# A change to a kernel

A Trainium2 kernel in raw Bass. Each change is traced through the code before it is run; then its result is given, and at the end why.

## The inputs

The reference program's inputs, by name, type and shape:

~~~text
x: float32 [4, 256, 256]
ctx_512: float32 [4, 256, 64]
g_xattn: float32 [1]
g_ffn: float32 [1]
L0_xattn_W0: float32 [8, 64, 32]
L0_xattn_a_self0: float32 [8, 32]
L0_xattn_a_neigh0: float32 [8, 32]
L0_xattn_b0: float32 [8, 32]
L0_xattn_W1: float32 [8, 256, 32]
L0_xattn_a_self1: float32 [8, 32]
L0_xattn_a_neigh1: float32 [8, 32]
L0_xattn_b1: float32 [8, 32]
L0_ffn_Wg1: float32 [8, 256]
L0_ffn_Wg2: float32 [8, 8]
L0_ffn_Wup: float32 [8, 128, 256]
L0_ffn_bup: float32 [8, 128]
L0_ffn_Wdown: float32 [8, 256, 128]
L0_ffn_bdown: float32 [8, 256]
~~~

## The kernel

This version passes the check below. Parts that the changes do not touch are left out, as marked.

~~~python
from contextlib import ExitStack
import numpy as np
import concourse.bass as bass
from concourse import mybir
ALU = mybir.AluOpType
ACT = mybir.ActivationFunctionType
AX = mybir.AxisListType
F32 = mybir.dt.float32
F32R = mybir.dt.float32r
BF16 = mybir.dt.bfloat16
I32 = mybir.dt.int32
U32 = mybir.dt.uint32
P = 128
B, N, D = 4, 256, 256
FIN = 64
H, FO = 8, 32
E, HE = 8, 128
T = B * N
NT = T // P
C = N // P
STEPS = B * E
WARM_MMS = 12
FILL_MMS = 2
PICK_LAG = 8
DOWN_LAG = PICK_LAG + 3
# ... lines 26 to 44 stand in the diff
EPS = 1e-5
MASK = 1e10
LRELU = 0.2
PK_B0, PK_GATE, PK_BUP, PK_WG1, PK_WG2 = 0, 2, 4, 12, 28
PK = PK_WG2 + E * E
def build(nc, x, ctx_t, w0, small, w1, bias_2, b0_r, b1_r, wup, wdown, bdown_2, check_w, avec, out):
    with ExitStack() as stack:
        def sb(name, shape, dt=F32):
            return stack.enter_context(nc.sbuf_tensor(name, shape, dt))
        def sem(name):
            return stack.enter_context(nc.semaphore(name))
# ... lines 56 to 81 left out
        expert_no = sb("expert_no", [P, E])
# ... lines 83 to 95 left out
        xa = sb("xa", [P, NT, D])
# ... lines 97 to 114 left out
        rstd = sb("rstd", [P, NT])
        shift = sb("shift", [P, NT])
        xn = sb("xn", [P, NT, D])
        xt_hi, xt_lo = sb("xt_hi", [P, B, C, N], F32R), sb("xt_lo", [P, B, C, N], F32R)
        gate_in = sb("gate_in", [P, NT, E])
        gate_h = sb("gate_h", [P, NT, E])
        gate_prod = sb("gate_prod", [P, C, E, E])
        logits = sb("logits", [P, NT, E])
        ltop = sb("ltop", [P, NT, 8])
        lidx = sb("lidx", [P, NT, 8], U32)
# ... lines 125 to 132 stand in the diff
        score_parts = sb("score_parts", [P, NT, 4, 32])
        score_t = sb("score_t", [P, B, N], F32R)
        score_rows = sb("score_rows", [P, B - FIRST_SPREAD, N])
        score_bc = sb("score_bc", [P, B - FIRST_SPREAD, E, N])
        score_hbm = {b: nc.dram_tensor(f"score_hbm{b}", [1, E * N], F32) for b in range(FIRST_SPREAD, B)}
        act_sb = sb("act_sb", [P, SILU_SLOTS, N])
        hid = sb("hid", [P, 2, N])
        hid_hi, hid_lo = sb("hid_hi", [P, HID_SLOTS, N], F32R), sb("hid_lo", [P, HID_SLOTS, N], F32R)
        out_sb = sb("out_sb", [P, NT, D])
        pick_f = out_sb[:, 0:E * P // D, :].rearrange("k a (b n) -> k (a b) n", n=P)
# ... lines 143 to 148 left out
        mask, a01_bc, a23_bc, b_bc = slots(xn[:])
# ... lines 150 to 166 left out
        x_in = [sem(f"x_in{b}") for b in range(B)]
        ctx_ld, ctx2_ld, w0_ld, small_ld, w1_ld, bias_ld, wup_ld, wdown_ld, bdown_ld, check_ld = (
            sem(n) for n in ("ctx_ld", "ctx2_ld", "w0_ld", "small_ld", "w1_ld", "bias_ld", "wup_ld", "wdown_ld", "bdown_ld", "check_ld"))
        warm_rdy, warm_mm = sem("warm_rdy"), sem("warm_mm")
        raw_zero, ident_bf_rdy, ident_rdy, pick_raw, pick_rdy, consts_rdy, ones_r_rdy, gates_rdy, bias_zero, bdown_zero, score_zero, ctx_ones = (
            sem(n) for n in ("raw_zero", "ident_bf_rdy", "ident_rdy", "pick_raw", "pick_rdy", "consts_rdy", "ones_r_rdy",
                             "gates_rdy", "bias_zero", "bdown_zero", "score_zero", "ctx_ones"))
        wup_hi_rdy, wup_lo_rdy, wup_lo3_rdy = sem("wup_hi_rdy"), sem("wup_lo_rdy"), sem("wup_lo3_rdy")
        wdown_hi_rdy, wdown_lo_rdy, bdown_hi_rdy, bdown_rdy, wg1_hi_rdy, wg1_lo_rdy, bias_hi_rdy, bias_rdy = (
            sem(n) for n in ("wdown_hi_rdy", "wdown_lo_rdy", "bdown_hi_rdy", "bdown_rdy", "wg1_hi_rdy", "wg1_lo_rdy",
                             "bias_hi_rdy", "bias_rdy"))
        top_rdy, onehot_rdy, onehot2_rdy, turn_mm, onehot_t_rdy, twice_mm, source0_rdy, source_rdy, leader_rdy = (
            sem(n) for n in ("top_rdy", "onehot_rdy", "onehot2_rdy", "turn_mm", "onehot_t_rdy", "twice_mm",
                             "source0_rdy", "source_rdy", "leader_rdy"))
        leader_st, leader2_ld, z_st, rows_ld = ({b: sem(f"{n}{b}") for b in range(FIRST_PICKED, B)}
                                                for n in ("leader_st", "leader2_ld", "z_st", "rows_ld"))
        feat0_mm, neg0_rdy, exp0_rdy, h1_rdy = (sem(n) for n in ("feat0_mm", "neg0_rdy", "exp0_rdy", "h1_rdy"))
        feat1_mm, neg1_rdy, exp1_rdy, z_rdy, gather_mm, xa_rdy = (
            sem(n) for n in ("feat1_mm", "neg1_rdy", "exp1_rdy", "z_rdy", "gather_mm", "xa_rdy"))
        peaks_part, peaks_rdy, peaks_mm, peak_max_rdy, peak_diag_rdy, peaks_all_mm, peaks_all_rdy = (
            sem(n) for n in ("peaks_part", "peaks_rdy", "peaks_mm", "peak_max_rdy", "peak_diag_rdy", "peaks_all_mm",
                             "peaks_all_rdy"))
        check_step, xsq_rdy, flag_step, good_rdy, good_mm, flag_rdy = (
            sem(n) for n in ("check_step", "xsq_rdy", "flag_step", "good_rdy", "good_mm", "flag_rdy"))
        stat_rdy, mv_rdy, veps_rdy, rstd_rdy, shift_rdy, xn_rdy, xn2_rdy, xt_mm, xt_hi_rdy, xt_lo_rdy = (
            sem(n) for n in ("stat_rdy", "mv_rdy", "veps_rdy", "rstd_rdy", "shift_rdy", "xn_rdy", "xn2_rdy", "xt_mm",
                             "xt_hi_rdy", "xt_lo_rdy"))
# ... lines 194 to 200 stand in the diff
                             "stored"))
        g_bc_ld, g_graph_ld, g_stat, g_mv, g_vec, g_sqrt, g_feat_mm, g_feat, g_diag, g_row_mm, g_max, g_exp = (
            sem(n) for n in ("g_bc_ld", "g_graph_ld", "g_stat", "g_mv", "g_vec", "g_sqrt", "g_feat_mm", "g_feat", "g_diag",
                             "g_row_mm", "g_max", "g_exp"))
        g_alpha, g_alpha_mm, g_alpha_t, g_out_mm, g_z, g_neg, g_zexp, g_h, g_h_mm, g_h_t, g_xa = (
            sem(n) for n in ("g_alpha", "g_alpha_mm", "g_alpha_t", "g_out_mm", "g_z", "g_neg", "g_zexp", "g_h", "g_h_mm",
                             "g_h_t", "g_xa"))
        block = stack.enter_context(nc.Block())
        VEC_HEAD = 5
# ... lines 210 to 216 stand in the diff
            return slice(C * b, C * b + C)
        def act_out(n):
            return act_sb[:, n % SILU_SLOTS, :]
        def score_marks(run, b):
            return 2 * (run * B + b + 1) + run * (B - FIRST_SPREAD) + max(0, b + 1 - FIRST_SPREAD)
        def down_sums(b, t):
            return bank[:, XT, 0:D] if (b, t) == (B - 1, 1) else bank[:, DOWN[b % 2], t * D:(t + 1) * D]
        def turned_bank():
            return bank[:, TURN, 0:N].bitcast(BF16).rearrange("p (c n) -> p c n", c=C)
        def up_bank(n):
# ... lines 227 to 240 left out
        def _(sp):
# ... lines 242 to 269 left out
            def score_out(run, b):
                k = b - FIRST_SPREAD
                sp.wait_ge(score_rows_rdy, run * (B - FIRST_SPREAD) + k + 1)
# ... lines 273 to 275 left out
                sp.dma_start(score_bc[:, k, :, :].rearrange("p e n -> p (e n)"),
                             score_hbm[b][:].broadcast_to([P, E * N])).then_inc(score_bc_ld[b], 16)
# ... lines 278 to 288 left out
            def general():
                sp.dma_start(b_bc[:, 0, :], b0_r.broadcast_to([P, H * FO])).then_inc(g_bc_ld, 16)
                sp.dma_start(b_bc[:, 1, :], b1_r.broadcast_to([P, H * FO])).then_inc(g_bc_ld, 16)
                for k in range(4):
                    sp.dma_start(a_bc[k][:, 0, :], avec[k].rearrange("h o -> (h o)").rearrange("(a n) -> a n", a=1)
                                 .broadcast_to([P, H * FO])).then_inc(g_bc_ld, 16)
# ... lines 295 to 301 left out
        def row_power(pool, run, b):
            nb = run * B + b
            pool.wait_ge(veps_rdy, 2 * nb + 2)
            nc.gpsimd.tensor_tensor(rstd[:, pair(b)], veps[:, pair(b)], powers[:, 0:C], ALU.pow).then_inc(rstd_rdy, 1)
            pool.wait_ge(rstd_rdy, nb + 1)
            nc.gpsimd.tensor_tensor(shift[:, pair(b)], nmean[:, pair(b)], rstd[:, pair(b)], ALU.mult).then_inc(shift_rdy, 1)
        def scores(pool, run, b):
            nb = run * B + b
            r = pair(b)
            done = [(run * (B - 1) + b - 1) * SCORE_STEPS]
            last = done[0] + SCORE_STEPS
            def link(ins, chained=True):
                done[0] += 1
# ... lines 315 to 330 stand in the diff
            if nb == 1:
                pool.wait_ge(score_zero, 1)
            if b >= FIRST_SPREAD:
                nc.gpsimd.tensor_copy(score_parts[:, r, ROW_PART, 0:E], score[:, r, :]).then_inc(score_rdy, 1)
            hi, whole = (v.rearrange("p t (a e) -> p t a e", a=1).broadcast_to([P, C, 2, E])
                         for v in (score_hi[:, r, :].bitcast(F32), score[:, r, :]))
            nc.gpsimd.tensor_copy(score_parts[:, r, 0:2, 0:E], hi).then_inc(score_rdy, 1)
            nc.gpsimd.tensor_tensor(score_parts[:, r, 0:2, E:2 * E], whole, hi,
                                    ALU.subtract).then_inc(score_rdy, 1)
            assert done[0] == last
        @block.gpsimd
        def _(pool):
# ... lines 343 to 356 left out
            nc.gpsimd.iota(expert_no[:], pattern=[[1, E]], base=0, channel_multiplier=0,
# ... lines 358 to 362 left out
            def rows_onehot(b):
                for t in range(C * b, C * b + C):
                    pool.wait_ge(top_rdy, t + 1)
                    nc.gpsimd.tensor_scalar(onehot[:, t, :], x_sb[:, t, :], top[:, t, 0:1], None,
                                            ALU.is_equal).then_inc(onehot2_rdy, 1)
# ... lines 368 to 394 left out
            row_power(pool, 0, 0)
# ... lines 396 to 400 left out
            row_power(pool, 0, 1)
            fetch(2)
            fetch(3)
            row_power(pool, 0, 2)
            scores(pool, 0, 1)
            done = [0]
            def link(ins):
                done[0] += 1
                ins.then_inc(check_step, 1)
                pool.wait_ge(check_step, done[0])
            def tt(o, a, b, op):
                link(nc.gpsimd.tensor_tensor(o, a, b, op))
            def ts(o, a, *rest):
                link(nc.gpsimd.tensor_scalar(o, a, *rest))
            def check_bound():
# ... lines 416 to 418 left out
                tt(feat0, cmax, c0, ALU.mult)
                tt(a0, as0, an0, ALU.add)
                tt(a1, as1, an1, ALU.add)
                tt(l1, feat0, b0max, ALU.add)
                ts(l1, l1, 1.0, None, ALU.max)
                tt(l1, l1, c1, ALU.mult)
                tt(l1, l1, a1, ALU.mult)
                tt(l0, feat0, a0, ALU.mult)
                tt(total, l0, l1, ALU.add)
                ts(margin, total, 3.0 / MASK, 200.0 / MASK + 2e-6, ALU.mult, ALU.add)
            def check_rows():
                pool.wait_ge(xsq_rdy, NT)
                ts(rms[:], xsq[:], 1.0 / D, EPS, ALU.mult, ALU.add)
                tt(rms[:], rms[:], powers[:, NT:2 * NT], ALU.pow)
                tt(lead[:], top[:, :, 0], top[:, :, 1], ALU.subtract)
                ts(size[:], top[:, :, 0], -1.0, 0.0, ALU.mult, ALU.max)
                ts(good[:], top[:, :, 0], 0.0, None, ALU.max)
                tt(size[:], size[:], good[:], ALU.add)
                tt(size[:], size[:], rms[:], ALU.add)
                ts(size[:], size[:], 2e-6, None, ALU.mult)
            def check_lead():
                ts(need[:], rms[:], bound[:, 6:7], None, ALU.mult)
                tt(need[:], need[:], size[:], ALU.add)
                tt(lead[:], lead[:], need[:], ALU.subtract)
                nc.gpsimd.tensor_scalar(good[:], lead[:], 0.0, None, ALU.is_gt).then_inc(good_rdy, 1)
            scores(pool, 0, 2)
            row_power(pool, 0, 3)
            scores(pool, 0, 3)
            check_rows()
            check_bound()
            check_lead()
            def general():
                for b in range(B):
                    row_power(pool, 1, b)
                for b in range(1, B):
                    scores(pool, 1, b)
            on_general(pool, general)
# ... lines 456 to 466 stand in the diff
        def act_diff(act, run, b):
            act.wait_ge(ldiff_rdy, run * B + b + 1)
            nc.scalar.activation(lth[:, pair(b)], ldiff[:, pair(b)], ACT.Tanh, scale=0.5).then_inc(lth_rdy, 1)
        def act_scores(act, run, b):
            act.wait_ge(score_mm, run * B + b + 1)
            if b >= FIRST_SPREAD:
                nc.scalar.copy(score_rows[ROW_AT:ROW_AT + E, b - FIRST_SPREAD, :],
                               bank[ROW_AT:ROW_AT + E, ROUTE, 0:N]).then_inc(score_rows_rdy, 1)
            nc.scalar.copy(score_t[:, b, :], bank[:, ROUTE, 0:N]).then_inc(score_t_rdy, 1)
        def act_silu(act, run, k):
            n = run * STEPS + k
# ... lines 478 to 480 left out
            nc.scalar.activation(act_out(n), bank[:, up_bank(n), 0:N], ACT.Silu,
                                 bias=bup_sb[:, k % E:k % E + 1]).then_inc(silu_rdy, 1)
        def act_hid(act, run, k):
            n = run * STEPS + k
            act.wait_ge(hid_rdy, n + 1)
            if n >= HID_SLOTS:
                act.wait_ge(down_mm, n - HID_SLOTS + 1)
            nc.scalar.copy(hid_hi[:, n % HID_SLOTS, :], hid[:, n % 2, :]).then_inc(hid_hi_rdy, 1)
        def act_experts(act, run, extra):
# ... lines 490 to 503 stand in the diff
                    act_scores(act, run, SCORE_AT[i])
                for step in extra.get(i, ()):
                    step()
                if run == 0 and i in SQUARE_STEPS:
                    t = SQUARE_STEPS.index(i)
                    nc.scalar.activation(out_sq(t), x_sb[:, t, :], ACT.Square, accum_out=xsq[:, t:t + 1]).then_inc(xsq_rdy, 1)
        def out_sq(t):
            return h1[:, t // 2, t % 2, :]
        @block.scalar
        def _(act):
# ... lines 514 to 525 left out
            def minus0(b):
                act.wait_ge(feat0_mm, b + 1)
                nc.scalar.activation(elu_exp[:, b, :, :], both(FEAT0[b]), ACT.Relu, scale=-1.0).then_inc(neg0_rdy, 1)
            def exp0(b):
                act.wait_ge(neg0_rdy, b + 1)
                nc.scalar.activation(elu_exp[:, b, :, :], elu_exp[:, b, :, :], ACT.Exp, scale=-1.0).then_inc(exp0_rdy, 1)
            def minus1(b):
                act.wait_ge(feat1_mm, b + 1)
                nc.scalar.activation(elu_exp[:, b, :, :], both(FEAT1[b]), ACT.Relu, scale=-1.0).then_inc(neg1_rdy, 1)
            def exp1(b):
                act.wait_ge(neg1_rdy, b + 1)
                nc.scalar.activation(elu_exp[:, b, :, :], elu_exp[:, b, :, :], ACT.Exp, scale=-1.0).then_inc(exp1_rdy, 1)
# ... lines 538 to 557 left out
            wup_part(1)
            wup_part(2)
            wup_part(3)
            source_copy(1)
            minus1(1)
            exp1(1)
            minus1(2)
            act_xt(act, 0, 0)
            exp1(2)
            minus1(3)
# ... lines 568 to 574 stand in the diff
                    nc.scalar.activation(grstd[:], gve[:], ACT.Sqrt).then_inc(g_sqrt, 1)
                    for l in range(2):
                        act.wait_ge(g_feat_mm, b * 2 + (l + 1))
                        nc.scalar.copy(feat, bank[:, 0, :]).then_inc(g_feat, 1)
                        with act.Fori(0, H) as h:
                            turn = b * (2 * H) + h + (l * H + 1)
                            act.wait_ge(g_max, turn)
                            for c in range(C):
                                nc.scalar.activation(pr[:, c, :], sc2[:, c, :], ACT.Exp, bias=nmax[:, c:c + 1],
                                                     accum_out=psum_p[:, c:c + 1]).then_inc(g_exp, 1)
                            act.wait_ge(g_alpha_mm, turn)
                            nc.scalar.copy(alpha_t, bank[:, 2, :]).then_inc(g_alpha_t, 1)
                        act.wait_ge(g_z, b * 2 + (l + 1))
                        nc.scalar.activation(gneg, gz, ACT.Relu, scale=-1.0).then_inc(g_neg, 1)
                        act.wait_ge(g_neg, b * 2 + (l + 1))
                        nc.scalar.activation(gexp, gneg, ACT.Exp, scale=-1.0).then_inc(g_zexp, 1)
                        if l == 0:
                            act.wait_ge(g_h_mm, b + 1)
# ... lines 593 to 599 stand in the diff
            nb = run * B + b
            if nb == 0:
                pe.wait_ge(ident_rdy, 1)
                pe.wait_ge(source_rdy, 1)
            else:
                pe.wait_ge(xt_lo_rdy, nb)
                pe.wait_ge(gate_in_rdy, nb)
            if b == 0:
                pe.wait_ge(xn_rdy, C * (run + 1))
            else:
                pe.wait_ge(xn2_rdy, run * (NT - C) + C * b)
            for c in range(C):
                for t in range(C):
                    mm = nc.tensor.transpose(both(XT)[:, c, t * P:(t + 1) * P], xn[:, C * b + t, c * P:(c + 1) * P], ident[:])
            mm.then_inc(xt_mm, 1)
        def pe_gate(pe, run, b):
            nb = run * B + b
            if nb == 0:
                pe.wait_ge(wg1_lo_rdy, 1)
            pe.wait_ge(xt_lo_rdy, nb + 1)
# ... lines 620 to 626 left out
        def pe_score(pe, run, b):
            nb = run * B + b
            pe.wait_ge(score_rdy, score_marks(run, b))
            if nb >= 1:
                pe.wait_ge(score_t_rdy, nb)
# ... lines 632 to 647 left out
        def pe_up(pe, run, k):
            n = run * STEPS + k
# ... lines 650 to 674 left out
        def pe_pick(pe, run, k):
            n = run * STEPS + k
# ... lines 677 to 686 left out
        def pe_down(pe, run, k):
            n = run * STEPS + k
            b, e = k // E, k % E
            nb = run * B + b
# ... lines 691 to 694 left out
            if e == 0 and nb < 2:
                pe.wait_ge(z_rdy, B - nb)
            if e == 0 and nb >= 2:
                pe.wait_ge(out_rdy, (nb - 1) * C)
# ... lines 699 to 702 left out
            for t in range(C):
# ... lines 704 to 712 left out
                if k == STEPS - 1 and t == 0:
                    mm.then_inc(first_half_mm, 1)
            mm.then_inc(down_mm, 1)
        def pe_experts(pe, run, extra):
            for i in range(SLOTS):
                if i < STEPS:
                    pe_up(pe, run, i)
                if PICK_LAG <= i < PICKED + PICK_LAG:
                    pe_pick(pe, run, i - PICK_LAG)
                for step in extra.get(i, ()):
                    step()
                if i in GATE_AT:
                    pe_gate(pe, run, GATE_AT[i])
                if i >= DOWN_LAG:
                    pe_down(pe, run, i - DOWN_LAG)
                if i in XT_AT:
# ... lines 729 to 737 stand in the diff
        @block.tensor
        def _(pe):
            def turn(b):
                if b == 0:
                    pe.wait_ge(ident_bf_rdy, 1)
                else:
                    pe.wait_ge(onehot_t_rdy, b)
                if b == 0:
                    pe.wait_ge(onehot_rdy, C)
                else:
# ... lines 748 to 877 left out
        def dve_stats(dve, run, b):
            for t in range(C * b, C * b + C):
                if run == 0:
                    dve.wait_ge(xa_rdy, t + 1)
                nc.vector.bn_stats(stat[:, t, :], xa[:, t, :]).then_inc(stat_rdy, 1)
        def dve_aggr(dve, run, b):
            for t in range(C * b, C * b + C):
                dve.wait_ge(stat_rdy, NT * run + t + 1)
                nc.vector.bn_aggr(mv[:, t, :], stat[:, t, :]).then_inc(mv_rdy, 1)
            dve.wait_ge(mv_rdy, C * (run * B + b + 1))
            nc.vector.tensor_scalar(veps[:, pair(b)], mv[:, pair(b), 1], EPS, None, ALU.add).then_inc(veps_rdy, 1)
            nc.vector.tensor_scalar(nmean[:, pair(b)], mv[:, pair(b), 0], -1.0, None, ALU.mult).then_inc(veps_rdy, 1)
        def dve_norm(dve, run):
            dve.wait_ge(rstd_rdy, run * B + 1)
            for t in range(C):
                nc.vector.tensor_scalar(xn[:, t, :], xa[:, t, :], mv[:, t, 0:1], rstd[:, t:t + 1],
                                        ALU.subtract, ALU.mult).then_inc(xn_rdy, 1)
# ... lines 895 to 897 left out
        def dve_gate_sum(dve, run, b):
            dve.wait_ge(gate_mm, run * B + b + 1)
            nc.vector.tensor_reduce(gate_in[:, pair(b), :],
                                    bank[:, XT, 0:C * 2 * E].rearrange("p (t k e) -> p t e k", t=C, k=2),
                                    AX.X, ALU.add).then_inc(gate_in_rdy, 1)
        def dve_logits(dve, run, b):
            nb = run * B + b
            r = pair(b)
            done = [nb * LOGIT_STEPS]
            def link(ins, chained=True):
                done[0] += 1
                ins.then_inc(logit_step, 1)
                if chained:
                    dve.wait_ge(logit_step, done[0])
            dve.wait_ge(gate_h_rdy, nb + 1)
            link(nc.vector.tensor_tensor(gate_prod[:],
                                         gate_h[:, r, :].rearrange("p t (a k) -> p t a k", a=1).broadcast_to([P, C, E, E]),
                                         wg2_sb.rearrange("p (a e) k -> p a e k", a=1).broadcast_to([P, C, E, E]), ALU.mult))
            link(nc.vector.tensor_reduce(logits[:, r, :], gate_prod[:], AX.X, ALU.add))
            for t in range(C * b, C * b + C):
                link(nc.vector.max(ltop[:, t, :], logits[:, t, :]), t == C * b + C - 1)
# ... lines 919 to 924 stand in the diff
            done = [run * FIRST_STEPS]
            def link(ins, chained=True):
                done[0] += 1
                ins.then_inc(first_step, 1)
                if chained:
                    dve.wait_ge(first_step, done[0])
            dve.wait_ge(lidx_rdy, C * (run * B + 1))
            link(nc.vector.tensor_copy(lidx_f[:, r, 0:2], lidx[:, r, 0:2]))
            link(nc.vector.tensor_tensor(same[:],
                                         expert_no[:].rearrange("p (t a e) -> p t a e", t=1, a=1).broadcast_to([P, C, 2, E]),
                                         lidx_f[:, r, 0:2].rearrange("p t (k a) -> p t k a", a=1).broadcast_to([P, C, 2, E]),
                                         ALU.is_equal), False)
            dve.wait_ge(lth_rdy, run * B + 1)
            link(nc.vector.tensor_scalar(prob0[:, :, 0], lth[:, r], 0.5, 0.5, ALU.mult, ALU.add), False)
            link(nc.vector.tensor_scalar(prob0[:, :, 1], lth[:, r], -0.5, 0.5, ALU.mult, ALU.add))
            link(nc.vector.tensor_tensor(hit0[:], same[:],
                                         prob0[:].rearrange("p t (k a) -> p t k a", a=1).broadcast_to([P, C, 2, E]), ALU.mult))
            link(nc.vector.tensor_tensor(score[:, r, :], hit0[:, :, 0, :], hit0[:, :, 1, :], ALU.add))
            link(nc.vector.tensor_copy(score_hi[:, r, :], score[:, r, :]))
# ... lines 944 to 947 left out
            hi, whole = (v.rearrange("p t (a e) -> p t a e", a=1).broadcast_to([P, C, 2, E])
                         for v in (score_hi[:, r, :].bitcast(F32), score[:, r, :]))
# ... lines 950 to 953 left out
        def dve_weigh(dve, run, k):
            n = run * STEPS + k
# ... lines 956 to 965 left out
            nc.vector.tensor_tensor(hid[:, n % 2, :], act_out(n), weight, ALU.mult).then_inc(hid_rdy, 1)
        def dve_weigh_lo(dve, run, k):
            n = run * STEPS + k
# ... lines 969 to 973 left out
        def dve_finish(dve, run, b):
# ... lines 975 to 980 left out
            for t in range(C):
                if (b, t) == (B - 1, 1):
                    dve.wait_ge(down_mm, (run + 1) * STEPS)
                nc.vector.scalar_tensor_tensor(out=out_sb[:, C * b + t, :], in0=down_sums(b, t),
                                               scalar=gates[:, 1:2], in1=xa[:, C * b + t, :],
                                               op0=ALU.mult, op1=ALU.add).then_inc(out_rdy, 1)
        def dve_experts(dve, run, extra):
            for i in range(STEPS + PICK_LAG + 1):
                if PICK_LAG <= i < STEPS + PICK_LAG:
# ... lines 990 to 995 stand in the diff
                    step()
                if i in FINISH_AT:
# ... lines 998 to 1005 stand in the diff
            nc.vector.memset(warm_in[:].bitcast(F32), 1.0).then_inc(warm_rdy, 1)
            nc.vector.memset(ctx_sb[FIN:P, :], 1.0).then_inc(ctx_ones, 1)
            nc.vector.memset(bias_sb[:], 0.0).then_inc(bias_zero, 1)
            nc.vector.memset(ones_r[:].bitcast(F32), 1.0).then_inc(ones_r_rdy, 1)
            nc.vector.memset(bdown_sb[:], 0.0).then_inc(bdown_zero, 1)
            nc.vector.memset(score_parts[:], 0.0).then_inc(score_zero, 1)
            nc.vector.memset(peaks[:], 0.0).then_inc(peaks_part, 1)
            def rows_top(b):
                dve.wait_ge(x_in[b], 16)
                for t in range(C * b, C * b + C):
                    nc.vector.max(top[:, t, :], x_sb[:, t, :]).then_inc(top_rdy, 1)
            def rows_onehot(b):
                for t in range(C * b, C * b + C):
                    dve.wait_ge(top_rdy, t + 1)
                    nc.vector.tensor_scalar(onehot[:, t, :], x_sb[:, t, :], top[:, t, 0:1], None,
                                            ALU.is_equal).then_inc(onehot_rdy, 1)
# ... lines 1022 to 1025 left out
            def elu0(b):
                dve.wait_ge(exp0_rdy, b + 1)
                nc.vector.scalar_tensor_tensor(out=h1[:, b, :, :], in0=elu_exp[:, b, :, :], scalar=-1.0,
                                               in1=both(FEAT0[b]), op0=ALU.add, op1=ALU.max).then_inc(h1_rdy, 1)
            def elu1(b):
                dve.wait_ge(exp1_rdy, b + 1)
                nc.vector.scalar_tensor_tensor(out=elu_exp[:, b, :, :], in0=elu_exp[:, b, :, :], scalar=-1.0,
                                               in1=both(FEAT1[b]), op0=ALU.add, op1=ALU.max).then_inc(z_rdy, 1)
# ... lines 1034 to 1038 left out
            def wdown_part(q):
                _, es = quarter(q)
                if q == 0:
                    dve.wait_ge(wdown_ld, 16)
                    dve.wait_ge(wdown_hi_rdy, 16)
                nc.vector.tensor_tensor(wdown_lo[:, es, :], wdown_sb[:, es, :], wdown_hi[:, es, :].bitcast(F32),
                                        ALU.subtract).then_inc(wdown_lo_rdy, 1)
            def gated(b):
                if b == 0:
                    dve.wait_ge(gates_rdy, 1)
                if b > 0:
                    if b < FIRST_PICKED:
                        dve.wait_ge(gather_mm, C + b)
                    else:
                        dve.wait_ge(rows_ld[b], 16 * C)
                    nc.vector.scalar_tensor_tensor(out=xa[:, pair(b), :], in0=both(GATHER[b][0]) if b < FIRST_PICKED else rows[:, b, :, :],
                                                   scalar=gates[:, 0:1], in1=x_sb[:, pair(b), :], op0=ALU.mult, op1=ALU.add).then_inc(xa_rdy, C)
                    return
                for t in range(C):
                    dve.wait_ge(gather_mm, t + 1)
                    nc.vector.scalar_tensor_tensor(out=xa[:, C * b + t, :], in0=bank[:, GATHER[b][t], t * D:(t + 1) * D],
                                                   scalar=gates[:, 0:1], in1=x_sb[:, C * b + t, :],
                                                   op0=ALU.mult, op1=ALU.add).then_inc(xa_rdy, 1)
# ... lines 1062 to 1082 left out
            gated(0)
            dve_stats(dve, 0, 0)
            dve_aggr(dve, 0, 0)
# ... lines 1086 to 1091 left out
            gated(1)
            dve_stats(dve, 0, 1)
            dve_gate_sum(dve, 0, 0)
            dve_aggr(dve, 0, 1)
# ... lines 1096 to 1098 left out
            def check_ctx():
                dve.wait_ge(peaks_part, 1)
                nc.vector.tensor_reduce(peaks[0:FIN, 0:1], ctx_sb[0:FIN, :], AX.X, ALU.max, apply_absolute_value=True).then_inc(peaks_part, 1)
            def check_weights():
# ... lines 1103 to 1105 left out
                nc.vector.tensor_reduce(colsum[:, 0:2], w0t, AX.X, ALU.add, apply_absolute_value=True).then_inc(peaks_part, 1)
                nc.vector.tensor_reduce(colsum[:, 2:4], w1t, AX.X, ALU.add, apply_absolute_value=True).then_inc(peaks_part, 1)
            def check_small():
                nc.vector.tensor_reduce(peaks[0:H, 3:7], a_sb[:], AX.X, ALU.add, apply_absolute_value=True).then_inc(peaks_part, 1)
# ... lines 1110 to 1113 left out
            def check_peak_max():
                dve.wait_ge(peaks_mm, 1)
                nc.vector.tensor_reduce(peak_max[:], bank[:, CHECK, CHECK_COL:CHECK_COL + P], AX.X, ALU.max
                                        ).then_inc(peak_max_rdy, 1)
                dve.wait_ge(peak_max_rdy, 1)
                nc.vector.tensor_scalar(peak_diag[:], ident[:], peak_max[:, 0:1], None, ALU.mult).then_inc(peak_diag_rdy, 1)
            def check_peaks_all():
                dve.wait_ge(peaks_all_mm, 1)
                nc.vector.tensor_copy(peaks_all[:], bank[:, CHECK, CHECK_COL:CHECK_COL + 8]).then_inc(peaks_all_rdy, 1)
            def check_flag():
                dve.wait_ge(good_mm, 1)
                nc.vector.tensor_reduce(flag_f[:], bank[:, CHECK, CHECK_COL:CHECK_COL + NT], AX.X, ALU.min).then_inc(flag_step, 1)
                dve.wait_ge(flag_step, 1)
# ... lines 1127 to 1137 stand in the diff
                    nc.vector.bn_stats(xstat[:, t, :], x_sb[:, t, :]).then_inc(g_stat, 1)
                for t in range(NT):
                    dve.wait_ge(g_stat, t + 1)
                    nc.vector.bn_aggr(xmv[:, t, :], xstat[:, t, :]).then_inc(g_mv, 1)
                dve.wait_ge(g_mv, NT)
                with dve.Fori(0, B) as b:
                    def link(ins, base):
                        ins.then_inc(g_vec, 1)
                        dve.wait_ge(g_vec, base)
                    g0 = b * VEC_GRAPH
                    link(nc.vector.tensor_scalar(gve[:], xmv[:, bass.ds(b * C, C), 1], EPS, None, ALU.add), g0 + 1)
                    dve.wait_ge(g_sqrt, b + 1)
                    link(nc.vector.reciprocal(grstd[:], grstd[:]), g0 + 2)
                    for c in range(C):
                        rows = x_sb[:, bass.ds(b * C + c, 1), :].rearrange("p a n -> p (a n)")
                        link(nc.vector.tensor_scalar(mask[:, c, :], rows, xmv[:, bass.ds(b * C + c, 1), 0],
                                                     grstd[:, c:c + 1], ALU.subtract, ALU.mult), g0 + (3 + c))
                    link(nc.vector.tensor_scalar(mask, mask, -1.0, 1.0, ALU.mult, ALU.add), g0 + 5)
                    link(nc.vector.tensor_scalar(mask, mask, -MASK, None, ALU.mult), g0 + 6)
                    dve.wait_ge(g_bc_ld, 96)
                    for l in range(2):
                        l0 = g0 + (6 + l * VEC_LAYER)
                        dve.wait_ge(g_feat, b * 2 + (l + 1))
                        for k in range(2):
                            link(nc.vector.tensor_tensor(fprod, feat,
                                                         a_bc[2 * l + k].broadcast_to([P, C, H * FO]),
                                                         ALU.mult), l0 + (2 * k + 1))
                            nc.vector.tensor_reduce(att[:, k, :, :], fprod.rearrange("p c (h o) -> p c h o", h=H),
                                                    AX.X, ALU.add).then_inc(g_vec, 1)
                            if k == 0:
                                dve.wait_ge(g_vec, l0 + 2)
                        with dve.Fori(0, H) as h:
# ... lines 1170 to 1172 left out
                            for j in range(C):
                                ins = nc.vector.tensor_scalar(diag[:, j, :], ident[:], att[:, 1, j, bass.ds(h, 1)], None, ALU.mult)
                            ins.then_inc(g_diag, 1)
                            dve.wait_ge(g_row_mm, turn)
                            for i in range(C):
                                link(nc.vector.tensor_scalar(sc[:, i, :], bank[:, 1, 0:N], att[:, 0, i, bass.ds(h, 1)],
                                                             None, ALU.add), h0 + (1 + i))
                            link(nc.vector.scalar_tensor_tensor(out=sc2, in0=sc, scalar=LRELU, in1=sc,
                                                                op0=ALU.mult, op1=ALU.max), h0 + 3)
                            link(nc.vector.tensor_tensor(sc2, sc2, mask, ALU.add), h0 + 4)
                            nc.vector.tensor_reduce(nmax[:], sc2, AX.X, ALU.max, negate=True).then_inc(g_max, 1)
                            dve.wait_ge(g_exp, turn * 2)
                            link(nc.vector.reciprocal(rsum[:], psum_p[:]), h0 + 5)
                            for i in range(C):
                                nc.vector.tensor_scalar(alpha[:, i, :], pr[:, i, :], rsum[:, i:i + 1], None,
                                                        ALU.mult).then_inc(g_alpha, 1)
                        dve.wait_ge(g_out_mm, b * (2 * H) + (l + 1) * H)
                        nc.vector.tensor_tensor(gz, bank[:, 3, :].rearrange("p (c n) -> p c n", c=C),
                                                b_bc[:, l:l + 1, :].broadcast_to([P, C, H * FO]), ALU.add).then_inc(g_z, 1)
                        dve.wait_ge(g_zexp, b * 2 + (l + 1))
                        nc.vector.scalar_tensor_tensor(out=gh, in0=gexp, scalar=-1.0, in1=gz, op0=ALU.add,
                                                       op1=ALU.max).then_inc(g_h, 1)
                        dve.wait_ge(g_h, b * 2 + (l + 1))
                    nc.vector.scalar_tensor_tensor(out=xa[:, bass.ds(b * C, C), :], in0=gh, scalar=gates[:, 0:1], in1=x_sb[:, bass.ds(b * C, C), :],
                                                   op0=ALU.mult, op1=ALU.add).then_inc(g_xa, 1)
                    dve.wait_ge(g_xa, b + 2)
                for b in range(B):
                    dve_stats(dve, 1, b)
                    dve_aggr(dve, 1, b)
                dve_norm(dve, 1)
                dve_xt(dve, 1, 0)
                dve_gate_sum(dve, 1, 0)
                dve_logits(dve, 1, 0)
                dve_route(dve, 1)
                dve_experts(dve, 1, {})
            on_general(dve, general)
_OUT = ("out", (B, N, D))
def kernel(x, ctx_512, g_xattn, g_ffn, L0_xattn_W0, L0_xattn_a_self0, L0_xattn_a_neigh0, L0_xattn_b0, L0_xattn_W1,
# ... lines 1211 to 1223 left out
    small = np.concatenate([
        b0.reshape(C, P).T,
        np.broadcast_to(np.concatenate([a(g_xattn), a(g_ffn)]).reshape(1, 2), (P, 2)),
        a(L0_ffn_bup).T,
        by_partition(a(L0_ffn_Wg1).T),
        np.broadcast_to(a(L0_ffn_Wg2).reshape(1, E * E), (P, E * E)),
# ... lines 1230 to 1257 left out
~~~

## The check

Each version is built for the chip and then run in the instruction-level simulator with its race detector on. The run must end, and the outputs must be finite and agree with the reference within bounds. A version can fail by a data race, a semaphore race, a deadlock, NaN or inf, wrong values, a read of memory that it has not written, or a refusal by the build. The simulator fills memory that was never written with NaN and refuses most reads of bytes that still belong to an earlier tile.

## Change 1, to the kernel above

~~~diff
--- before.py
+++ after.py
@@ -26,19 +26,21 @@
 SILU_SLOTS = PICK_LAG + 2
 HID_SLOTS = 4
 SLOTS = STEPS + DOWN_LAG
-NORM_AT = {3: 1, 12: 2, 18: 3}
-XT_AT = {6: 1, 13: 2, 19: 3}
-XT_LOW_AT = {6: 1, 13: 2, 20: 3}
-GATE_AT = {8: 1, 14: 2, 21: 3}
-LOGITS_AT = {9: 1, 15: 2, 22: 3}
-DIFF_AT = {10: 1, 16: 2, 23: 3}
-SCORE_AT = {7: 0, 14: 1, 18: 2, 25: 3}
-FINISH_AT = {21: 0, 28: 1, 36: 2}
+NORM_AT = {2: ((1, 0),), 3: ((1, 1),), 11: ((2, 0), (2, 1)), 16: ((3, 0),), 17: ((3, 1),)}
+XT_AT = {5: 1, 13: 2, 19: 3}
+XT_LOW_AT = {5: 1, 13: 2, 19: 3}
+GATE_AT = {8: 1, 15: 2, 21: 3}
+TANH_AT = {9: 1, 16: 2, 22: 3}
+LOGITS_AT = {10: 1, 16: 2, 22: 3}
+DIFF_AT = {1: 0, 11: 1, 17: 2, 23: 3}
+SCORE_AT = {6: 0, 14: 1, 20: 2, 26: 3}
+FINISH_AT = {23: 0, 28: 1, 36: 2}
+CHECK_AT = 25
 FIRST_SPREAD = 2
 PICKED = FIRST_SPREAD * E
 ROW_AT = 64
 FIRST_PICKED = 2
-SQUARE_STEPS = (11, 16, 17, 20, 21, 22, 23, 24)
+SQUARE_STEPS = (12, 15, 18, 20, 21, 22, 23, 24)
 WQ = 4
 EQ = E // WQ
 KS = 32 + 2 * E
@@ -125,8 +127,7 @@
         lidx_f = sb("lidx_f", [P, NT, 8])
         ldiff = sb("ldiff", [P, NT])
         lth = sb("lth", [P, NT])
-        prob = sb("prob", [P, 2, NT])
-        hit = sb("hit", [P, 2, NT, E])
+        pool_same, pool_hit, pool_prob = sb("pool_same", [P, NT, 2, E]), sb("pool_hit", [P, C, 2, E]), sb("pool_prob", [P, C, 2])
         same, hit0, prob0 = sb("same", [P, C, 2, E]), sb("hit0", [P, C, 2, E]), sb("prob0", [P, C, 2])
         score = sb("score", [P, NT, E])
         score_hi = sb("score_hi", [P, NT, E], F32R)
@@ -194,7 +195,7 @@
         gate_mm, gate_in_rdy, gate_h_rdy, logit_step, ldiff_rdy, lidx_rdy, lth_rdy, score_step, first_step, score_rdy, score_mm, score_t_rdy = (
             sem(n) for n in ("gate_mm", "gate_in_rdy", "gate_h_rdy", "logit_step", "ldiff_rdy", "lidx_rdy", "lth_rdy",
                              "score_step", "first_step", "score_rdy", "score_mm", "score_t_rdy"))
-        score_rows_rdy = sem("score_rows_rdy")
+        score_rows_rdy, lidx_f_rdy, same_rdy = sem("score_rows_rdy"), sem("lidx_f_rdy"), sem("same_rdy")
         score_st, score_bc_ld = ({b: sem(f"{n}{b}") for b in range(FIRST_SPREAD, B)} for n in ("score_st", "score_bc_ld"))
         up_mm, pick_mm, silu_rdy, hid_rdy, hid_hi_rdy, hid_lo_rdy, down_mm, first_half_mm, out_rdy, stored = (
             sem(n) for n in ("up_mm", "pick_mm", "silu_rdy", "hid_rdy", "hid_hi_rdy", "hid_lo_rdy", "down_mm", "first_half_mm", "out_rdy",
@@ -210,7 +211,7 @@
         VEC_LAYER = 4 + H * VEC_HEAD
         VEC_GRAPH = 6 + 2 * VEC_LAYER
         LOGIT_STEPS = 2 + C
-        SCORE_STEPS = 9
+        SCORE_STEPS = 5
         ROW_PART = ROW_AT // 32
         FIRST_STEPS = 7
         def pair(b):
@@ -315,16 +316,13 @@
                 ins.then_inc(score_step, 1)
                 if chained:
                     pool.wait_ge(score_step, done[0])
-            pool.wait_ge(lidx_rdy, C * (nb + 1))
-            link(nc.gpsimd.tensor_copy(lidx_f[:, r, 0:2], lidx[:, r, 0:2]))
             pool.wait_ge(lth_rdy, nb + 1)
-            link(nc.gpsimd.tensor_scalar(prob[:, 0, r], lth[:, r], 0.5, 0.5, ALU.mult, ALU.add), False)
-            link(nc.gpsimd.tensor_scalar(prob[:, 1, r], lth[:, r], -0.5, 0.5, ALU.mult, ALU.add))
-            for k in range(2):
-                for t in range(C * b, C * b + C):
-                    link(nc.gpsimd.tensor_scalar(hit[:, k, t, :], expert_no[:], lidx_f[:, t, k:k + 1], prob[:, k, t:t + 1],
-                                                 ALU.is_equal, ALU.mult), k == 1 and t == C * b + C - 1)
-            link(nc.gpsimd.tensor_tensor(score[:, r, :], hit[:, 0, r, :], hit[:, 1, r, :], ALU.add))
+            link(nc.gpsimd.tensor_scalar(pool_prob[:, :, 0], lth[:, r], 0.5, 0.5, ALU.mult, ALU.add), False)
+            link(nc.gpsimd.tensor_scalar(pool_prob[:, :, 1], lth[:, r], -0.5, 0.5, ALU.mult, ALU.add))
+            pool.wait_ge(same_rdy, run * (B - 1) + b)
+            link(nc.gpsimd.tensor_tensor(pool_hit[:], pool_same[:, r, :, :],
+                                         pool_prob[:].rearrange("p t (k a) -> p t k a", a=1).broadcast_to([P, C, 2, E]), ALU.mult))
+            link(nc.gpsimd.tensor_tensor(score[:, r, :], pool_hit[:, :, 0, :], pool_hit[:, :, 1, :], ALU.add))
             link(nc.gpsimd.tensor_copy(score_hi[:, r, :], score[:, r, :]))
             if run >= 1:
                 pool.wait_ge(score_mm, run * B)
@@ -456,11 +454,10 @@
         def act_xt(act, run, b):
             act.wait_ge(xt_mm, run * B + b + 1)
             nc.scalar.copy(xt_hi[:, b, :, :], both(XT)).then_inc(xt_hi_rdy, 1)
-        def act_norm(act, run, b):
+        def act_norm(act, run, b, t):
             act.wait_ge(shift_rdy, run * B + b + 1)
-            for t in range(C):
-                nc.scalar.activation(xn[:, C * b + t, :], xa[:, C * b + t, :], ACT.Identity, bias=shift[:, C * b + t:C * b + t + 1],
-                                     scale=rstd[:, C * b + t:C * b + t + 1]).then_inc(xn2_rdy, 1)
+            nc.scalar.activation(xn[:, C * b + t, :], xa[:, C * b + t, :], ACT.Identity, bias=shift[:, C * b + t:C * b + t + 1],
+                                 scale=rstd[:, C * b + t:C * b + t + 1]).then_inc(xn2_rdy, 1)
         def act_gate(act, run, b):
             act.wait_ge(gate_in_rdy, run * B + b + 1)
             nc.scalar.activation(gate_h[:, pair(b), :], gate_in[:, pair(b), :], ACT.Tanh).then_inc(gate_h_rdy, 1)
@@ -490,14 +487,14 @@
             for i in range(STEPS + PICK_LAG):
                 if i < STEPS:
                     act_silu(act, run, i)
-                if i in LOGITS_AT:
-                    act_gate(act, run, LOGITS_AT[i])
+                if i in TANH_AT:
+                    act_gate(act, run, TANH_AT[i])
                 if i in DIFF_AT:
                     act_diff(act, run, DIFF_AT[i])
                 if i >= PICK_LAG:
                     act_hid(act, run, i - PICK_LAG)
-                if i in NORM_AT:
-                    act_norm(act, run, NORM_AT[i])
+                for b, t in NORM_AT.get(i, ()):
+                    act_norm(act, run, b, t)
                 if i in XT_AT:
                     act_xt(act, run, XT_AT[i])
                 if i in SCORE_AT:
@@ -568,7 +565,7 @@
             exp1(3)
             nc.scalar.preload_act_table(ACT.Silu)
             act_gate(act, 0, 0)
-            act_experts(act, 0, {2: [lambda: act_diff(act, 0, 0)]})
+            act_experts(act, 0, {})
             def general():
                 with act.Fori(0, B) as b:
                     act.wait_ge(g_vec, b * VEC_GRAPH + 1)
@@ -593,7 +590,6 @@
                             nc.scalar.copy(gh_t, bank[:, 4, :]).then_inc(g_h_t, 1)
                 act_xt(act, 1, 0)
                 act_gate(act, 1, 0)
-                act_diff(act, 1, 0)
                 act_experts(act, 1, {})
             on_general(act, general)
         def pe_xt(pe, run, b):
@@ -729,9 +725,9 @@
                     pe_xt(pe, run, XT_AT[i])
                 if i in SCORE_AT:
                     pe_score(pe, run, SCORE_AT[i])
-                if run == 0 and i == 3 * E + 1:
+                if run == 0 and i == CHECK_AT + 1:
                     pe_peaks_turn(pe)
-                if run == 0 and i == 3 * E + 3:
+                if run == 0 and i == CHECK_AT + 3:
                     pe_peaks_spread(pe)
                 if run == 0 and i == STEPS + 5:
                     pe_good_count(pe)
@@ -919,6 +915,14 @@
             nc.vector.tensor_tensor(ldiff[:, r], ltop[:, r, 0], ltop[:, r, 1], ALU.subtract).then_inc(ldiff_rdy, 1)
             for t in range(C * b, C * b + C):
                 nc.vector.max_index(lidx[:, t, :], ltop[:, t, :], logits[:, t, :]).then_inc(lidx_rdy, 1)
+            if b >= 1:
+                dve.wait_ge(lidx_rdy, C * (nb + 1))
+                nc.vector.tensor_copy(lidx_f[:, r, 0:2], lidx[:, r, 0:2]).then_inc(lidx_f_rdy, 1)
+                dve.wait_ge(lidx_f_rdy, run * (B - 1) + b)
+                nc.vector.tensor_tensor(pool_same[:, r, :, :],
+                                        expert_no[:].rearrange("p (t a e) -> p t a e", t=1, a=1).broadcast_to([P, C, 2, E]),
+                                        lidx_f[:, r, 0:2].rearrange("p t (k a) -> p t k a", a=1).broadcast_to([P, C, 2, E]),
+                                        ALU.is_equal).then_inc(same_rdy, 1)
             assert done[0] == (nb + 1) * LOGIT_STEPS
         def dve_route(dve, run):
             r = pair(0)
@@ -990,6 +994,8 @@
                     dve_weigh(dve, run, i - PICK_LAG)
                 if i > PICK_LAG:
                     dve_weigh_lo(dve, run, i - PICK_LAG - 1)
+                if i in GATE_AT:
+                    dve_gate_sum(dve, run, GATE_AT[i])
                 if i in LOGITS_AT:
                     dve_logits(dve, run, LOGITS_AT[i])
                 for step in extra.get(i, ()):
@@ -998,8 +1004,6 @@
                     dve_finish(dve, run, FINISH_AT[i])
                 if i in XT_LOW_AT:
                     dve_xt(dve, run, XT_LOW_AT[i])
-                if i in GATE_AT:
-                    dve_gate_sum(dve, run, GATE_AT[i])
             dve_finish(dve, run, B - 1)
         @block.vector
         def _(dve):
@@ -1127,11 +1131,11 @@
                 nc.vector.tensor_scalar(flag_f[:], flag_f[:], float(P), None, ALU.is_lt).then_inc(flag_step, 1)
                 dve.wait_ge(flag_step, 2)
                 nc.vector.tensor_copy(flag[:], flag_f[:]).then_inc(flag_rdy, 1)
-            dve_experts(dve, 0, {0: [lambda: wdown_part(0)], 7: [lambda: wdown_part(1)], 8: [lambda: wdown_part(2)],
-                                 9: [lambda: gated(2)], 10: [lambda: dve_stats(dve, 0, 2), lambda: dve_aggr(dve, 0, 2)],
-                                 11: [lambda: wdown_part(3)], 12: [lambda: gated(3)], 14: [lambda: dve_stats(dve, 0, 3)],
-                                 16: [lambda: dve_aggr(dve, 0, 3)], 17: [check_ctx], 19: [check_weights], 23: [check_small],
-                                 3 * E + 2: [check_peak_max], 3 * E + 4: [check_peaks_all], STEPS + 6: [check_flag]})
+            dve_experts(dve, 0, {0: [lambda: wdown_part(0)], 6: [lambda: wdown_part(1)], 7: [lambda: gated(2)],
+                                 8: [lambda: dve_stats(dve, 0, 2)], 9: [lambda: dve_aggr(dve, 0, 2)], 11: [lambda: wdown_part(2)],
+                                 12: [lambda: gated(3)], 14: [lambda: wdown_part(3), lambda: dve_stats(dve, 0, 3)],
+                                 15: [lambda: dve_aggr(dve, 0, 3)], 18: [check_ctx], 20: [check_weights], CHECK_AT: [check_small],
+                                 CHECK_AT + 2: [check_peak_max], CHECK_AT + 4: [check_peaks_all], STEPS + 7: [check_flag]})
             def general():
                 nc.vector.memset(nmax[:], 0.0).then_inc(g_xa, 1)
                 for t in range(NT):
~~~

### Trace

1. The diff, hunk by hunk.
 - Constants: step tables for norm, xt, gate, tanh, logits, diff, score, finish and squares move; `NORM_AT` now lists (b, t) pairs; `TANH_AT` and `CHECK_AT` are new.
 - SBUF: `prob`, `hit` go; `pool_same`, `pool_hit`, `pool_prob` come.
 - Semaphores `lidx_f_rdy`, `same_rdy` are added. `SCORE_STEPS` goes 9 to 5.
 - Pool `scores`: the index copy and four compare-multiplies become one multiply by `pool_same`.
 - `act_norm` handles one t; `act_experts` uses `TANH_AT` and the pairs; `act_diff(…, 0)` moves to step 1 in both runs.
 - PE: the check turns use `CHECK_AT`.
 - DVE: `dve_logits` makes `lidx_f` and `pool_same` for b >= 1; `dve_gate_sum` comes before `dve_logits`; the extra table moves.

2. Link counts in `scores`. There are two `pool_prob` writes, one `pool_hit`, one `score`, one `score_hi`: 5 links. `done` starts at (run*3 + b - 1)*5, so run 0 gives 0..5, 5..10, 10..15, and run 1 b=1 starts at 15. `assert done[0] == last` holds. The first prob write is unchained, but the second waits for both counts before `pool_hit` reads.

3. New names. `pool_prob[:, :, 0]` is [P, 2], like `lth[:, r]`. `pool_hit` is [P, C, 2, E] and `pool_same[:, r, :, :]` has that shape. All operands are SBUF, so GpSimd touches no PSUM. Each partition stays on its own core, and the waits on `score_step` separate dependent Pool instructions, as the Trainium skill's GPSIMD page demands when a core reads what another wrote. Growth is small: `pool_same` has 128 fp32 per partition, 512 bytes, against 576 bytes freed from `prob` and `hit`.

4. Does `pool_same` reach Pool ordered? DVE waits `lidx_rdy` at C*(nb + 1), copies with `lidx_f_rdy` +1, waits `lidx_f_rdy` at run*3 + b, and compares with `same_rdy` +1. For run 0 b=1 this is `lidx_rdy` 4, `lidx_f_rdy` 1, `same_rdy` 1; for run 1 b=3 it is 16, 6, 6. Pool waits `same_rdy` at run*3 + b, the same numbers. Those semaphores have one incrementing engine each, and the removed Pool wait on `lidx_rdy` is replaced on DVE.

5. Split norm counts. `xn2_rdy` gets +1 per (b, t). `pe_xt` b=1 waits 2, supplied by ACT steps 2 and 3; b=2 waits 4, by step 11; b=3 waits 6, by steps 16 and 17. The numbers agree. Whether the `shift_rdy` waits can be met is a separate matter, below.

6. `act_diff(0)` at step 1. `dve_route` waits `lth_rdy` at run*B + 1 before `dve_experts`. ACT issues silu 0 and 1 first; in run 0 it formerly issued silu 0, 1 and 2 first, so the dependence shrinks. In run 1 `dve_xt(dve, 1, 0)` stands before `dve_route`, and silu 0 and 1 need only early up matmuls. The waits inside `pe_up` are left out; no printed line closes a cycle.

7. First trips of graph 1. Pool's `row_power(0, 1)` is printed before the fetches, and its `shift_rdy` 2 meets ACT's norm at step 2. PE turns at step 5, ACT copies at 5, DVE takes the low part at 5. PE `pe_gate` at 8, DVE sum at 8, ACT tanh at 9, DVE logits at 10, ACT diff at 11. Each producer's step precedes or equals its consumer's, and within equal steps PE issues before the sum needs it.

8. Middle trips, graph 2. `gated(2)` at DVE 7, stats at 8, aggr at 9, giving `veps_rdy` 6. Pool's `row_power(pool, 0, 2)` stands before `scores(pool, 0, 1)`, so `shift_rdy` reaches 3 without waiting on a score. ACT norm (2,0) and (2,1) at step 11 can go. Pool then enters `scores(0, 1)`: `lth_rdy` 2 from ACT step 11 (diff is issued before norm there) and `same_rdy` 1 from DVE step 10. That closes.

9. Graph 3: can ACT step 16 pass? Its norm (3,0) runs `act.wait_ge(shift_rdy, run * B + b + 1)`, which is 4. The fourth `shift_rdy` increment of run 0 comes from `row_power(pool, 0, 3)`. The unchanged Pool order is

 `scores(pool, 0, 2)`
 `row_power(pool, 0, 3)`
 `scores(pool, 0, 3)`

 So `row_power(0, 3)` is behind `scores(0, 2)` on Pool's sequencer. That call begins with `pool.wait_ge(lth_rdy, nb + 1)`, nb = 2, so it needs `lth_rdy` 3.

10. Who raises `lth_rdy` to 3? Only `act_diff`, once per graph: graph 0 at ACT step 1, graph 1 at step 11, graph 2 at step 17 by `DIFF_AT = {1: 0, 11: 1, 17: 2, 23: 3}`. At ACT step 16 the value is 2. ACT executes its waits in program order, and step 16's norm wait stands before step 17's silu and diff. The loop is therefore: ACT step 16 waits for Pool's `row_power(0, 3)`; Pool waits in `scores(0, 2)` for ACT step 17.

11. Could something break the loop? `general` calls `row_power(pool, 1, b)`, but it stands after the run 0 calls and behind the same block. The ACT order inside a step does not help, because diff and norm lie in different steps. DVE can deliver: aggr(3) at step 15 gives `veps_rdy` 8, and logits 2 at step 16 gives `ldiff_rdy` 3 once ACT's tanh, placed before norm in step 16, is done. None of that raises `shift_rdy` to 4. In the old tables diff 2 sat at step 16 and norm 3 at step 18, so `lth_rdy` 3 came first; the swap in order is what makes the cycle.

12. The rest, briefly. `wdown_part` 2 at DVE 11 and 3 at 14 precede PE downs 4 and 6 at slots 15 and 17; most waits in `pe_down` are left out. The check turns are PE 26 and 28 against DVE 25, 27, 29, and the flag at 39 is within the 41 DVE steps. Squares use eight steps for eight tiles. None of these is reached before ACT step 16 in a way that matters.

13. Weighing. Steps 2 to 8 show no fault in the new buffers and counts. Steps 9 and 10 give a cycle of two in-order sequencers that is independent of timing: ACT holds at `shift_rdy` >= 4 with 3, Pool holds at `lth_rdy` >= 3 with 2. PE and DVE then run dry behind ACT. The forecast is a hang in run 0, at ACT's expert step 16.

Verdict before the run: it deadlocks (chance of passing: 3 in 100).

### Result

The version deadlocked.

~~~text
DeadlockException: Deadlock detected!
simulate(): machine quiescent with 22 timeline(s) still parked — deadlock:
  core 0 I-1392: parked on SemWait { wait: SyncWait { sync_type: semaphore, id: 210, ant_name: Some("silu_rdy"), wait_mode: sem_ge_imm, wait_value: Some(18), wait_reg: None }, receive_overhead_ns: 29 }
  core 0 I-245: parked on SemWait { wait: SyncWait { sync_type: semaphore, id: 195, ant_name: Some("lth_rdy"), wait_mode: sem_ge_imm, wait_value: Some(3), wait_reg: None }, receive_overhead_ns: 35 }
  core 0 I-2749: parked on SemWait { wait: SyncWait { sync_type: semaphore, id: 212, ant_name: Some("hid_hi_rdy"), wait_mode: sem_ge_imm, wait_value: Some(10), wait_reg: None }, receive_overhead_ns: 11 }
[cut]
~~~

## Trying a fix

Steps 9 and 10 found it: I-245 at `lth_rdy` 3 is Pool in `scores(0, 2)`; `silu_rdy` 18 and `hid_hi_rdy` 10 await ACT step 17. The message is cut before any `shift_rdy` row. `row_power(pool, 0, 3)` must precede `scores(pool, 0, 2)`, which leaves `NORM_AT` intact.

~~~diff
--- before.py
+++ after.py
@@ -440,6 +440,6 @@
                 tt(lead[:], lead[:], need[:], ALU.subtract)
                 nc.gpsimd.tensor_scalar(good[:], lead[:], 0.0, None, ALU.is_gt).then_inc(good_rdy, 1)
+            row_power(pool, 0, 3)
             scores(pool, 0, 2)
-            row_power(pool, 0, 3)
             scores(pool, 0, 3)
             check_rows()
~~~

`row_power(0, 3)` now needs only `veps_rdy` 8, from DVE step 15. Its graph 2 sum needs PE slot 15 and ACT step 13, neither behind `scores(0, 2)`. ACT step 16 can pass, and step 17 then gives `lth_rdy` 3. No count or buffer changes. The new risk is Pool waiting longer before `scores(0, 2)`, which PE needs only at slot 20. A fault hidden behind the hang, in left-out waits or bank sharing, is the main remaining doubt. Chance of passing: 88 in 100.

The patched version passed the check.

The patched version passed: run 0 ends, and no fault in left-out waits or bank sharing shows in the simulator; it was not run on a chip. The patch cures the fault. It holds `scores(0, 2)` back by no new event: that call first waits for `lth_rdy` 3, which needs `ldiff_rdy` 3 from DVE step 16, and the DVE's program has `veps_rdy` 8 before that, at step 15. So the new risk that the try named, Pool waiting longer for `veps_rdy` 8, was none; only the two instructions of `row_power` come first. "now needs only `veps_rdy` 8" leaves out `pool.wait_ge(rstd_rdy, nb + 1)`, raised by Pool's own preceding instruction. `general` already places every `row_power` before `scores`.

## Why change 1 failed

The deciding rule comes from the code: each engine's program meets its waits in order, so a wait holds back every later increment of that engine, however unrelated. Before the change, the table order protected Pool's order: diff 2 at 16 stood ahead of norm 3 at 18. A chip would hang too, by the Trainium skill's hang page, "Debugging Trainium Hangs", on unsatisfiable semaphore waits; not run.

The trace in hindsight. Steps 9 and 10 decided it and hold; the message confirms `lth_rdy` 3. Step 11's comparison with the old order is also right. The failing run left open the left-out waits in `pe_up` and `pe_down`, on which steps 6 and 12 could say nothing; the patched version settles them for the check only.

To carry over. When a step table moves one engine's waits earlier or its increments later, as both happened here, take each wait that now stands ahead of an increment it used to follow. List the producer engine's calls ahead of the increment that this wait needs, and check that none of them waits, directly or through another engine, for something that the first engine raises only after the wait.
